# A change to a kernel

A Trainium2 kernel in raw Bass. Each change is traced through the code before it is run; then its result is given, and at the end why.

## The inputs

The reference program's inputs, by name, type and shape:

~~~text
x: float32 [32, 128, 512]
ctx_512: float32 [32, 128, 128]
g_xattn: float32 [1]
g_ffn: float32 [1]
L0_ffn_Wg1: float32 [8, 512]
L0_ffn_Wg2: float32 [8, 8]
L0_ffn_Wup: float32 [8, 256, 512]
L0_ffn_bup: float32 [8, 256]
L0_ffn_Wdown: float32 [8, 512, 256]
L0_ffn_bdown: float32 [8, 512]
~~~

## The kernel

This version passes the check below. Parts that the changes do not touch are left out, as marked.

~~~python
import concourse.bass as bass
from concourse import mybir
from contextlib import ExitStack
F32 = mybir.dt.float32
F32R = mybir.dt.float32r
BF16 = mybir.dt.bfloat16
I32 = mybir.dt.int32
U32 = mybir.dt.uint32
ALU = mybir.AluOpType
ACT = mybir.ActivationFunctionType
X_AXIS = mybir.AxisListType.X
P = 128
B, S, D = 32, 128, 512
KV, G, HD = 8, 4, 16
H = KV * G
E, HE = 8, 256
DC, HC = D // P, HE // P
PAIRS = KV // 2
ROWS32 = 2 * HD
HALF = G * P
SEG = tuple(range(10, B + 1, 2))
GAP = SEG[1] - SEG[0]
LEVELS = len(SEG)
STAGES = LEVELS + 1
GROUPS = STAGES * E
KNOWN = 4
SURE = (KNOWN + 1) * E
PAIR = 2 * E
PAD = 64
REGION = B * S + P
ROWS = E * REGION
TILES = 2 * B + E - 1
EARLY = 2 * SEG[0] - (E - 1)
MIDDLE = 2 * SEG[KNOWN - 1]
PARTS = ((0, MIDDLE), (MIDDLE, TILES))
LATE = B - 4
WCHUNK = 512
WCOLS = E * (DC * HE + HC * D)
DOWN0 = E * DC * HE
EPS = 1e-5
TAB0 = 24
SPIN_FIRST = 10
SPIN_NEXT = 4
UP = 12582912.0
O_LOAD, O_NORM, O_S, O_ST, O_OUT, O_GATE, O_ROUTE, O_SLOT = range(8)
STEPS = B + O_SLOT
SOLO = B - 1 + O_GATE
YRING = 5
RRING = 5
LAG = 9
RING = 4
LOADS = 4
def valid(b, n=B):
    return not isinstance(b, int) or 0 <= b < n
def wait(eng, sem, value):
    if not isinstance(value, int) or value > 0:
        eng.wait_ge(sem, value)
def pipeline(step, steps, unroll):
    for s in range(steps):
        step(s, s % unroll)
def tiles_through(n):
    return 2 * n + E - 1
def level_of(m):
    return next(n for n in SEG if m < n)
def beside(s, j):
    return j % 2 == 1 and (s == O_S or (s == O_ST and j < 2))
def mix_steps():
    out, at = [], 0
    for m in range(B):
        at = max(at, 10 * (tiles_through(level_of(m)) + LAG))
        out.append(at // 10)
        at += 14
    return out
MIX = mix_steps()
TSTEPS = MIX[-1] + 8
def mixed_at(s):
    return [m for m in range(B) if MIX[m] == s]
def block_kernel(nc, x_d, ctx_d, gx_d, gf_d, wg1_d, wg2_d, w_d, bup_d, bdn_d, out_d):
    slots_d = nc.dram_tensor("slots", (ROWS, D), F32, kind="Internal").ap()
    y_d = nc.dram_tensor("expert_out", (TILES * P, D), F32, kind="Internal").ap()
    x2_d = nc.dram_tensor("x2_scratch", (B, S, D), F32, kind="Internal").ap()
    top = ExitStack()
    with top:
        def sb(name, shape, dt, stack=top):
            return stack.enter_context(nc.sbuf_tensor(name, shape, dt))
        def sem(name):
            return top.enter_context(nc.semaphore(name))
# ... lines 88 to 101 left out
        z_s = [sb(f"z_s{i}", [P, D], F32, p12) for i in range(RING)]
# ... lines 103 to 129 left out
        before = sb("before", [P, P], BF16, p1)
# ... lines 131 to 165 left out
        p1.close()
        p2 = ExitStack()
        bup = sb("bup", [P, E * HE], F32, p2)
        zh = [sb(f"zh{i}", [P, D], F32R, p2) for i in range(2)]
        zl = [sb(f"zl{i}", [P, D], F32R, p2) for i in range(2)]
        u_sb = [sb(f"u_sb{i}", [P, HE], F32, p2) for i in range(2)]
        t_sb = [sb(f"t_sb{i}", [P, HE], F32, p2) for i in range(2)]
        hh = [sb(f"hh{i}", [P, HE], F32R, p2) for i in range(2)]
        hl = [sb(f"hl{i}", [P, HE], F32R, p2) for i in range(2)]
        y_sb = [sb(f"y_sb{i}", [P, D], F32, p2) for i in range(2)]
        bdn = sb("bdn", [P, E * D], F32, p2)
        r_in = [sb("r_in0", [P, D], F32, p2)]
        pt = ExitStack()
        low = sb("low", [P, GROUPS], F32, pt)
        from_slot = sb("from_slot", [P, LEVELS * PAIR], F32, pt)
        back = sb("back", [P, LEVELS * PAIR], F32, pt)
        back_by = sb("back_by", [P, LEVELS * PAIR], F32, pt)
        shift = sb("shift", [P, 2 * B], F32, pt)
        newest = [sb(f"newest{i}", [P, PAD + GROUPS], F32, pt) for i in range(2)]
        cells = sb("cells", [P, (LEVELS - 1) * 2 * GAP * PAIR], F32, pt)
        pt.close()
        r_in += [sb(f"r_in{i}", [P, D], F32, p2) for i in range(1, RRING)]
        y1 = [sb(f"y1_{i}", [P, D], F32, p2) for i in range(YRING)]
        y2 = [sb(f"y2_{i}", [P, D], F32, p2) for i in range(YRING)]
        p2.close()
        p12.close()
        s_ps = top.enter_context(nc.psum_tensor("s_ps", [P, 2 * HALF], F32))
        st_ps = top.enter_context(nc.psum_tensor("st_ps", [P, 2 * HALF], F32))
        bank_q, bank_a, bank_b, bank_c = (top.enter_context(nc.psum_tensor(f"bank_{n}", [P, 512], F32)) for n in "qabc")
        bank = [s_ps[:, 0:512], s_ps[:, 512:1024], st_ps[:, 0:512], st_ps[:, 512:1024],
                bank_q[:, :], bank_a[:, :], bank_b[:, :], bank_c[:, :]]
        const_ready = sem("const_ready")
        const_dma = sem("const_dma")
        gate_ready, spin_ready = sem("gate_ready"), sem("spin_ready")
        x_loaded = [sem(f"x_loaded{i}") for i in range(2)]
        c_loaded = [sem(f"c_loaded{i}") for i in range(2)]
        res_loaded = [sem(f"res_loaded{i}") for i in range(2)]
        w_loaded = sem("w_loaded")
        w_hi_done, w_lo_done = sem("w_hi_done"), sem("w_lo_done")
        n_stats, n_mv, n_ve, n_rs, n_done = (sem(f"n_{n}") for n in ("stats", "mv", "ve", "rs", "done"))
# ... lines 206 to 210 left out
        exp_done = [sem(f"exp_done{i}") for i in range(2)]
        pv_done, o_copied, on_done = sem("pv_done"), sem("o_copied"), sem("on_done")
        rden_done, att_done, res_done = (sem(n) for n in ("rden_done", "att_done", "res_done"))
        res_stored = [sem(f"res_stored{i}") for i in range(2)]
# ... lines 215 to 217 left out
            sem(n) for n in ("zt_done", "zt_copied", "lg1_done", "th_done", "lg2_done", "lg_copied"))
        top_done, idx_done, idxf_done, masks_done, m12_done, gap_done = (
            sem(n) for n in ("top_done", "idx_done", "idxf_done", "masks_done", "m12_done", "gap_done"))
        rank_done, pos_done, run_done, slot_done, sloti_done, slotall_done = (
            sem(n) for n in ("rank_done", "pos_done", "run_done", "slot_done", "sloti_done", "slotall_done"))
        scattered = [sem(f"scattered{i}") for i in range(RING)]
        bup_loaded, bdn_loaded, late_half, late_done = (
            sem(n) for n in ("bup_loaded", "bdn_loaded", "late_half", "late_done"))
        tab_step, zero_done, ends_done, pads_done, exp2_done, coef_step, rows_done = (
            sem(n) for n in ("tab_step", "zero_done", "ends_done", "pads_done", "exp2_done", "coef_step", "rows_done"))
        tab_in = [sem(f"tab_in{i}") for i in range(2)]
        tile_loaded = [sem(f"tile_loaded{i}") for i in range(RING)]
        ft_done, zh_done, zl_done, up_done, u_done, tanh_done, h_done = (
            sem(n) for n in ("ft_done", "zh_done", "zl_done", "up_done", "u_done", "tanh_done", "h_done"))
        ht_done, hh_done, hl_done, dn_done, y_done = (sem(n) for n in ("ht_done", "hh_done", "hl_done", "dn_done", "y_done"))
        y_stored = [sem(f"y_stored{i}") for i in range(2)]
        held = [sem(f"held{i}") for i in range(1)]
        y1_loaded = [sem(f"y1_loaded{i}") for i in range(YRING)]
        y2_loaded = [sem(f"y2_loaded{i}") for i in range(YRING)]
        r_loaded = [sem(f"r_loaded{i}") for i in range(RRING)]
        mix1, scaled, mix2 = sem("mix1"), sem("scaled"), sem("mix2")
        stored = [sem(f"stored{i}") for i in range(RRING)]
        def expert_of(eng, t):
            return eng.value_load(tab_e[0:1, bass.ds(t, 1)], min_val=0, max_val=E - 1)
        block = top.enter_context(nc.Block())
        def ring2(b, p, per=16):
            return (b - p) * (per // 2) + per
        def ring4(b, q, per):
            return (b - q) * (per // 4) + per
        def scattered_all(eng):
            for b in range(B - RING, B):
                eng.wait_ge(scattered[b % RING], ring4(b, b % RING, 32))
        @block.sync
        def _(sp):
            def first_tiles():
                for b in range(SEG[0] - RING, SEG[0]):
                    sp.wait_ge(scattered[b % RING], ring4(b, b % RING, 32))
                sp.wait_ge(tab_in[0], 32)
                for t in range(RING):
                    row = sp.value_load(tab_r[0:1, t:t + 1], min_val=0, max_val=ROWS - P)
                    sp.dma_start(z_s[t][:, :], slots_d[bass.ds(row, P), :]).then_inc(tile_loaded[t], 16)
            def step(s, u):
                if s == SOLO:
                    sp.wait_ge(pv_done, 2 * B)
                    sp.wait_ge(on_done, 2 * B)
                    sp.dma_start(bdn[:, :], bdn_d.to_broadcast([P, E * D])).then_inc(bdn_loaded, 16)
                b, p = s - O_LOAD, (u - O_LOAD) % 2
                if valid(b):
                    wait(sp, n_done, b - 1)
                    sp.dma_start(x_in[p][:, :], x_d[bass.ds(b, 1), :, :].rearrange("a s d -> (a s) d")).then_inc(x_loaded[p], 16)
                    wait(sp, kt_done, b - 1)
                    wait(sp, v_done, b - 1)
                    sp.dma_start(c_in[p][:, :], ctx_d[bass.ds(b, 1), :, :].rearrange("a s d -> (a s) d")).then_inc(c_loaded[p], 16)
                b, p = s - O_OUT, (u - O_OUT) % 2
                if valid(b):
                    wait(sp, z_done, b - 1)
                    wait(sp, res_stored[p], ring2(b - 2, p))
                    sp.dma_start(x_res[p][:, :], x_d[bass.ds(b, 1), :, :].rearrange("a s d -> (a s) d")).then_inc(res_loaded[p], 16)
                b = s - O_LOAD
                if valid(b):
                    wait(sp, w_lo_done, b)
                    sp.dma_start(wst[:, :], w_d[bass.ds(b, 1), :, :].rearrange("a p n -> (a p) n")).then_inc(w_loaded, 16)
                b, p = s - O_GATE, (u - O_GATE) % 2
                if valid(b):
                    sp.wait_ge(res_done, b + 1)
                    sp.dma_start(x2_d[bass.ds(b, 1), :, :].rearrange("a s d -> (a s) d"), x_res[p][:, :]).then_inc(res_stored[p], 16)
                if s == SOLO - 2:
                    sp.wait_ge(w_lo_done, B)
# ... lines 286 to 292 left out
            def load_residual(m):
                wait(sp, stored[m % RRING], 16 * (m // RRING))
                sp.dma_start(r_in[m % RRING][:, :], x2_d[m:m + 1, :, :].rearrange("a s d -> (a s) d")
                             ).then_inc(r_loaded[m % RRING], 16)
            def store_mixed(m):
                if m < LATE:
                    sp.wait_ge(mix2, m + 1)
                else:
                    sp.wait_ge(late_done, m - LATE + 1)
                sp.dma_start(out_d[m:m + 1, :, :].rearrange("a s d -> (a s) d"), r_in[m % RRING][:, :]
                             ).then_inc(stored[m % RRING], 16)
            def load_tile(n):
                sp.wait_ge(ft_done, n - RING + 1)
                row = sp.value_load(tab_r[0:1, n:n + 1], min_val=0, max_val=ROWS - P)
                sp.dma_start(z_s[n % RING][:, :], slots_d[bass.ds(row, P), :]).then_inc(tile_loaded[n % RING], 16)
            for n in range(RING, RING + 3):
                load_tile(n)
            for s in range(TSTEPS):
                t, p = s - 4, s % 2
                if valid(t, TILES):
                    sp.wait_ge(y_done, t + 1)
                    sp.dma_start(y_d[t * P:(t + 1) * P, :], y_sb[p][:, :]).then_inc(y_stored[p], 16)
                if s == EARLY - 3:
                    scattered_all(sp)
                    sp.wait_ge(pads_done, 16 * E)
                if 4 <= s < EARLY + RING - 3:
                    load_tile(s + 3)
                if s == 6:
                    sp.wait_ge(ends_done, 1)
                    sp.wait_ge(zero_done, 1)
                    _, found = nc.values_load_multi_w_load_instructions(
                        ends[0:1, :], engines=[mybir.EngineType.SP], min_val=0, max_val=ROWS - P,
                        skip_runtime_bounds_check_because="an expert's rows end within its region")
                if 6 <= s < 6 + E // 2:
                    for row in found[2 * (s - 6):2 * (s - 5)]:
                        sp.dma_start(slots_d[bass.ds(row, P), :], r_in[0][:, :]).then_inc(pads_done, 16)
                if 20 <= s < 20 + RRING:
                    if s == 20:
# ... lines 331 to 333 left out
                        for b in range(B - 2, B):
                            sp.wait_ge(res_stored[b % 2], ring2(b, b % 2))
                    load_residual(s - 20)
                for m in mixed_at(s - 3):
# ... lines 338 to 341 left out
            for q in range(RRING):
                sp.wait_ge(stored[q], 16 * len(range(q, B, RRING)))
        @block.gpsimd
        def _(pool):
            g = nc.gpsimd
            def hold(i, n):
                wait(pool, held[i], n)
                g.tensor_tensor(tock[:, i:i + 1], tick[:, :], tick[:, :], ALU.mult).then_inc(held[i], 1)
# ... lines 350 to 383 left out
            def step_of(ins):
                link[0] += 1
                ins.then_inc(tab_step, 1)
            def then(ins):
                step_of(ins)
                pool.wait_ge(tab_step, link[0])
            def tiles_up(caps, counts):
                then(g.tensor_scalar(caps, counts, 1.0 / P, 0.5 - 0.5 / P, ALU.mult, ALU.add))
                then(g.tensor_scalar(caps, caps, UP, None, ALU.add))
                then(g.tensor_scalar(caps, caps, -UP, None, ALU.add))
# ... lines 394 to 409 left out
            def add_up(t, n, down):
                while n > down:
                    n //= 2
                    then(g.tensor_tensor(t[..., 0:n], t[..., 0:n], t[..., n:2 * n], ALU.add))
            def sum_step(i, far, n):
                then(g.tensor_tensor(scan[1 - i][:, PAD:PAD + n], scan[i][:, PAD:PAD + n],
                                     scan[i][:, PAD - far:PAD + n - far], ALU.add))
            def highest_yet(a, b, pad, n, far):
                while far < n:
                    here, there = a[:, pad:pad + n], b[:, pad:pad + n]
                    then(g.tensor_tensor(there, a[:, pad - far:pad + n - far], here, ALU.subtract))
                    then(g.tensor_scalar(there, there, 0.0, None, ALU.max))
                    then(g.tensor_tensor(there, there, here, ALU.add))
                    a, b, far = b, a, 2 * far
                return a[:, pad:pad + n]
# ... lines 425 to 478 left out
            def by_stage(t, lo=0, hi=STAGES):
                return t[:, lo * E:hi * E].rearrange("p (j e) -> p j e", e=E)
            def bases(n):
                return filled[:, 0:E].unsqueeze(1).to_broadcast([P, n, E])
# ... lines 483 to 495 left out
            def pairs_of(t):
                return t[:, :].rearrange("p (j e c) -> p j e c", e=E, c=2)
            def ways_back():
                step_of(g.tensor_copy(pairs_of(from_slot)[:, :, :, 0], bases(LEVELS)))
                then(g.tensor_scalar(pairs_of(from_slot)[:, :, :, 1], by_stage(cap, 0, LEVELS), float(P), None, ALU.mult))
                step_of(g.tensor_copy(pairs_of(back)[:, :, :, 0], by_stage(low, 0, LEVELS)))
                step_of(g.tensor_copy(pairs_of(back)[:, :, :, 1], by_stage(row0, 1)))
                then(g.tensor_tensor(pairs_of(from_slot)[:, :, :, 1], pairs_of(from_slot)[:, :, :, 1], bases(LEVELS),
                                     ALU.add))
                then(g.tensor_tensor(back_by[:, 1:LEVELS * PAIR], back[:, 1:LEVELS * PAIR],
                                     back[:, 0:LEVELS * PAIR - 1], ALU.subtract))
                then(g.tensor_copy(back_by[:, :].rearrange("p (j c) -> p j c", c=PAIR)[:, :, 0],
                                   back[:, :].rearrange("p (j c) -> p j c", c=PAIR)[:, :, 0]))
            def rows_of(lo, hi):
                first, last = (SEG[lo - 1] if lo else 0), SEG[hi - 1]
                nj, each = hi - lo, 2 * (last - first) // (hi - lo)
                cols = slice(2 * first, 2 * last)
                c = cells[:, 0:nj * each * PAIR].rearrange("p (j n c) -> p j n c", j=nj, c=PAIR)
                def per_level(t):
                    return (t[:, lo * PAIR:hi * PAIR].rearrange("p (j c) -> p j c", c=PAIR).unsqueeze(2)
                            .to_broadcast([P, nj, each, PAIR]))
                then(g.tensor_tensor(
                    c, slot_all[:, cols].rearrange("p (j n) -> p j n", j=nj).unsqueeze(3).to_broadcast(
                        [P, nj, each, PAIR]), per_level(from_slot), ALU.subtract))
                then(g.tensor_scalar(c, c, 0.0, None, ALU.is_ge))
                then(g.tensor_tensor(c, c, per_level(back_by), ALU.mult))
                add_up(c, PAIR, 1)
                then(g.tensor_tensor(shift[:, cols].rearrange("p (j n) -> p j n", j=nj),
                                     slot_all[:, cols].rearrange("p (j n) -> p j n", j=nj), c[:, :, :, 0],
                                     ALU.subtract))
                g.tensor_copy(rows_all[:, cols], shift[:, cols]).then_inc(rows_done, 1)
            def step(s, u):
# ... lines 528 to 531 left out
                def weight_rest(b):
                    pool.wait_ge(w_hi_done, b + 1)
                    g.tensor_tensor(w_lo[:, bass.ds(b * WCHUNK, WCHUNK)], wst[:, :],
                                    w_hi[:, bass.ds(b * WCHUNK, WCHUNK)].bitcast(F32),
                                    ALU.subtract).then_inc(w_lo_done, 1)
                if valid(b1) and s > O_OUT:
                    pool.wait_ge(nm_lo, min(b3 + 1, B))
                    weight_rest(b1)
                if valid(b5):
                    pool.wait_ge(res_loaded[p5_], ring2(b5, p5_))
                    pool.wait_ge(att_done, 2 * b5 + 2)
                    g.tensor_tensor(x_res[p5_][:, :], x_res[p5_][:, :], z[q5][:, :], ALU.add).then_inc(res_done, 1)
# ... lines 544 to 565 left out
                if valid(b7):
                    pool.wait_ge(sloti_done, b7 + 1)
                    hold(0, b7)
                    for j in range(2):
                        g.indirect_dma_start(
                            out=slots_d, out_offset=bass.IndirectOffsetOnAxis(ap=slot_i[q7][:, j:j + 1], axis=0),
                            in_=z[q7][:, :], in_offset=None).then_inc(scattered[q7], 16)
                if s == SOLO:
                    pool.wait_ge(st_done[1], 2 * B)
                    pool.wait_ge(on_done, 2 * B)
                    g.memset(r_in[0][:, :], 0.0).then_inc(zero_done, 1)
            pipeline(step, STEPS, RING)
            pool.wait_ge(run_done, B)
            for n in range(11):
                table(1, n)
            pool.wait_ge(slotall_done, B)
            scattered_all(pool)
            for b in range(B - 2, B):
                pool.wait_ge(res_stored[b % 2], ring2(b, b % 2))
            newest_tiles()
            ways_back()
            rows_of(0, 1)
            rows_of(1, LEVELS)
            def stored_through(n):
                for p in range(2):
                    pool.wait_ge(y_stored[p], ring2(n - 1 - (n - 1 - p) % 2, p))
            def gather(m, n):
                for j, (y, done, read) in enumerate(((y2, y2_loaded, mix1), (y1, y1_loaded, mix2))):
                    if m - YRING < LATE:
                        wait(pool, read, m - YRING + 1)
                    else:
                        pool.wait_ge(late_done, m - YRING - LATE + 1)
                    g.indirect_dma_start(out=y[m % YRING][:, :], out_offset=None,
                                         in_=y_d[0:tiles_through(n) * P, :],
                                         in_offset=bass.IndirectOffsetOnAxis(
                                             ap=rows_all[:, 2 * m + 1 - j:2 * m + 2 - j], axis=0)
                                         ).then_inc(done[m % YRING], 16)
            for s in range(TSTEPS):
                for m in mixed_at(s - 2):
                    if m >= LATE:
                        continue
                    pool.wait_ge(r_loaded[m % RRING], 16 * (m // RRING + 1))
                    pool.wait_ge(mix1, m + 1)
                    pool.wait_ge(h_done, min(s - 1, TILES))
                    g.tensor_tensor(r_in[m % RRING][:, :], r_in[m % RRING][:, :], y1[m % YRING][:, :],
                                    ALU.add).then_inc(mix2, 1)
# ... lines 612 to 618 left out
        def _(act):
# ... lines 620 to 627 left out
            def gate_tanh(b):
                act.wait_ge(lg1_done, b + 1)
                wait(act, lg2_done, b)
                a.activation(th_sb[:, :], bank_c[0:E, S:2 * S], ACT.Tanh).then_inc(th_done, 1)
            def gate_rows(b):
                act.wait_ge(zt_done, b + 1)
                wait(act, lg1_done, b)
                a.activation(z_t[:, :], bank_c[:, :], ACT.Copy).then_inc(zt_copied, 1)
            def finished_rows(b, q, p):
                act.wait_ge(o_shift, b + 1)
                a.activation(z[q][:, :], x_res[p][:, :], ACT.Identity, bias=shift_o[:, 0:1],
                             scale=rs_o[:, 0:1]).then_inc(z_done, 1)
            def step(s, u):
# ... lines 641 to 645 left out
                def exps(b, half, i):
                    act.wait_ge(st_done[half], 2 * b + i + 1)
                    if i == 0:
                        wait(act, pv_done, 2 * b + half - 1)
                    out = probs[:, :].rearrange("t (h k j n) -> t h k j n", h=2, k=2, j=2)[:, half, :, i, :]
                    a.activation(out, st_ps[:, :].rearrange("t (k n) -> t k n", k=2), ACT.Exp,
                                 scale=HD ** -0.5).then_inc(exp_done[half], 1)
                def o_out(b, grp):
                    act.wait_ge(pv_done, 2 * b + grp + 1)
                    wait(act, on_done, 2 * b + grp)
                    a.activation(o_sb[:, :], bank_a[:, :], ACT.Copy).then_inc(o_copied, 1)
                def queries_and_keys():
                    act.wait_ge(kt_done, b1 + 1)
                    wait(act, st_done[1], 2 * (b1 - 4) + 2)
                    for i in range(2):
                        a.activation(k_t[r1][:, i * P:(i + 1) * P], bank_c[:, 0:P], ACT.Copy,
                                     scale=parity[:, i:i + 1]).then_inc(kt_copied, 1)
                    act.wait_ge(qt_done, b1 + 1)
                    a.activation(q_t[r1][:, :], bank_q[:, :], ACT.Copy).then_inc(qt_copied, 1)
                def weight_chunk():
                    if valid(s):
                        act.wait_ge(w_loaded, 16 * (s + 1))
                        a.activation(w_hi[:, bass.ds(s * WCHUNK, WCHUNK)], wst[:, :],
                                     ACT.Copy).then_inc(w_hi_done, 1)
# ... lines 670 to 685 left out
                if valid(b1):
                    act.wait_ge(c_loaded[p1_], ring2(b1, p1_))
                    wait(act, pv_done, 2 * (b1 - 3))
                    a.activation(v_aug[r1][:, :].rearrange("p (k c) -> p k c", c=32)[:, :, 0:HD],
                                 c_in[p1_][:, :].rearrange("p (k d) -> p k d", d=HD), ACT.Copy,
# ... lines 691 to 707 left out
            def hidden(t):
                p = t % 2
                act.wait_ge(ht_done, t + 1)
                wait(act, dn_done, t - 1)
                a.activation(hh[p][:, :], bank[4 + p][:, 0:HE], ACT.Copy).then_inc(hh_done, 1)
            def tile_rows(t):
                p = t % 2
                act.wait_ge(ft_done, t + 1)
                wait(act, up_done, t - 1)
                a.activation(zh[p][:, :], bank[p][:, :], ACT.Copy).then_inc(zh_done, 1)
                n = t + RING
                if n < TILES:
# ... lines 720 to 729 left out
            def tile_tanh(t):
                p = t % 2
                act.wait_ge(u_done, t + 1)
                wait(act, ht_done, t - 1)
                a.activation(t_sb[p][:, :], u_sb[p][:, :], ACT.Tanh, scale=0.5).then_inc(tanh_done, 1)
# ... lines 735 to 778 left out
        def _(dve):
            v = nc.vector
            def constants():
                dve.wait_ge(const_ready, 20)
                dve.wait_ge(parity_done, 2)
                v.tensor_reduce(parity[:, 1:2], tooth[:, :], X_AXIS, ALU.add).then_inc(parity_done, 1)
                dve.wait_ge(parity_done, 3)
                v.tensor_scalar(parity[:, 0:1], parity[:, 1:2], -1.0, 1.0, ALU.mult, ALU.add).then_inc(parity_done, 1)
                dve.wait_ge(parity_done, 4)
                for i in range(2):
                    v.tensor_copy(pick[i][:, :], parity[:, i:i + 1].to_broadcast([P, P])).then_inc(pick_done, 1)
            def weights_sum(b, grp):
                o = bank_b[:, :].rearrange("p (g k c) -> p g k c", g=G, c=32)
                dve.wait_ge(on_done, 2 * b + grp + 1)
                v.reciprocal(rden[:, :].rearrange("p (g k) -> p g k", g=G), o[:, :, :, HD]).then_inc(rden_done, 1)
            def attend(b, q, grp):
                o = bank_b[:, :].rearrange("p (g k c) -> p g k c", g=G, c=32)
                dve.wait_ge(rden_done, 2 * b + grp + 1)
                if grp == 0:
                    wait(dve, scattered[q], ring4(b - RING, q, 32))
                v.tensor_tensor(
                    z[q][:, :].rearrange("p (k g d) -> p g k d", g=G, d=HD)[:, :, 4 * grp:4 * grp + 4, :],
                    o[:, :, :, 0:HD],
                    rden[:, :].rearrange("p (g k) -> p g k", g=G).unsqueeze(3).to_broadcast([P, G, 4, HD]),
                    ALU.mult).then_inc(att_done, 1)
            link = [0]
            def then(ins):
                link[0] += 1
                ins.then_inc(coef_step, 1)
                dve.wait_ge(coef_step, link[0])
            def weights_of_choices(n):
                if n == 0:
                    dve.wait_ge(exp2_done, 1)
                    then(v.tensor_scalar(coef[0][:, :], egap[:, :], 1.0, None, ALU.add))
                if n == 1:
                    then(v.reciprocal(coef[0][:, :], coef[0][:, :]))
                if n == 2:
                    dve.wait_ge(gate_ready, 1)
                    then(v.tensor_scalar(coef[0][:, :], coef[0][:, :], gates[:, 1:2], None, ALU.mult))
                if n == 3:
                    v.tensor_tensor(coef[1][:, :], coef[0][:, :], egap[:, :], ALU.mult).then_inc(coef_step, 1)
            def both_masks(b, p):
                dve.wait_ge(masks_done, 2 * b + 2)
                v.tensor_tensor(m12[p][:, :], m1[p][:, :], m2[p][:, :], ALU.add).then_inc(m12_done, 1)
            def place(b, counts):
                dve.wait_ge(rank_done, b + 1)
                wait(dve, run_done, b)
                v.tensor_tensor(pos[:, :], counts[:, 0:E], filled[:, bass.ds(b * E, E)], ALU.add).then_inc(pos_done, 1)
                v.tensor_tensor(filled[:, bass.ds(b * E + E, E)], filled[:, bass.ds(b * E, E)],
                                counts[:, E:2 * E], ALU.add).then_inc(run_done, 1)
            def slots(b, p):
                dve.wait_ge(pos_done, b + 1)
                v.tensor_tensor_reduce(out=junk[:, 0:E], in0=m1[p][:, :], in1=pos[:, :], scale=1.0,
                                       scalar=0.0, op0=ALU.mult, op1=ALU.add,
                                       accum_out=slot_f[:, 0:1]).then_inc(slot_done, 1)
                v.tensor_tensor_reduce(out=junk[:, E:2 * E], in0=m2[p][:, :], in1=pos[:, :], scale=1.0,
                                       scalar=0.0, op0=ALU.mult, op1=ALU.add,
                                       accum_out=slot_f[:, 1:2]).then_inc(slot_done, 1)
            def slots_out(b, q):
                dve.wait_ge(slot_done, 2 * b + 2)
                v.tensor_copy(slot_i[q][:, :], slot_f[:, :]).then_inc(sloti_done, 1)
                v.tensor_copy(slot_all[:, bass.ds(b * 2, 2)], slot_f[:, :]).then_inc(slotall_done, 1)
            def logits(b, p, sums):
                dve.wait_ge(lg2_done, b + 1)
                v.tensor_copy(lg_sb[p][:, :], sums[:, 0:E]).then_inc(lg_copied, 1)
            def highest(b, p):
                dve.wait_ge(lg_copied, b + 1)
                v.max(top8[:, :], lg_sb[p][:, :]).then_inc(top_done, 1)
            def choices(b, p):
                dve.wait_ge(top_done, b + 1)
                v.tensor_scalar(gap_all[:, bass.ds(b, 1)], top8[:, 1:2], top8[:, 0:1], None,
                                ALU.subtract).then_inc(gap_done, 1)
                v.max_index(idx8[:, :], top8[:, :], lg_sb[p][:, :]).then_inc(idx_done, 1)
            def choices_out(b):
                dve.wait_ge(idx_done, b + 1)
                v.tensor_copy(idxf[:, :], idx8[:, 0:2]).then_inc(idxf_done, 1)
            def masks(b, p):
                dve.wait_ge(idxf_done, b + 1)
                v.tensor_scalar(m1[p][:, :], e_no[:, :], idxf[:, 0:1], None,
                                ALU.is_equal).then_inc(masks_done, 1)
                v.tensor_scalar(m2[p][:, :], e_no[:, :], idxf[:, 1:2], None,
                                ALU.is_equal).then_inc(masks_done, 1)
            def step(s, u):
# ... lines 862 to 869 left out
                def maxima(j):
                    half, i = j // 2, j % 2
                    src = st_ps if beside(s, j) else s_ps
                    dve.wait_ge(s_done, 4 * b2 + j + 1)
                    out = (nmax[p2_][:, :].rearrange("s (g k) -> s g k", g=G)[:, 2 * i:2 * i + 2, 4 * half:4 * half + 4]
                           .rearrange("s g (r c) -> s r g c", r=2))
                    v.tensor_reduce(out, src[:, :].rearrange("s (r g c t) -> s r g c t", r=2, g=2, c=2),
                                    X_AXIS, ALU.max, negate=True).then_inc(max_done, 1)
                def statistics():
                    dve.wait_ge(x_loaded[p0_], ring2(b0, p0_))
                    wait(dve, n_mv, b0)
                    v.bn_stats(st_n[:, :], x_in[p0_][:, :]).then_inc(n_stats, 1)
                    dve.wait_ge(n_stats, b0 + 1)
                    v.bn_aggr(mv_n[p0_][:, :], st_n[:, :]).then_inc(n_mv, 1)
# ... lines 884 to 905 left out
                if valid(b1):
                    dve.wait_ge(n_rs, b1 + 1)
                    wait(dve, qt_done, b1)
                    v.tensor_scalar(q_perm[:, :].rearrange("s (g k d) -> s k g d", g=G, d=HD),
                                    x_in[p1_][:, :].rearrange("s (k g d) -> s k g d", g=G, d=HD),
                                    mv_n[p1_][:, 0:1], rs_n[p1_][:, :], ALU.subtract, ALU.mult).then_inc(n_done, 1)
                if valid(b2):
                    maxima(1)
                if valid(b0) and s <= O_ST:
                    statistics()
                if valid(b7):
                    choices(b7, p7_)
                if valid(b7):
                    choices_out(b7)
                if valid(b7):
                    masks(b7, p7_)
                if valid(b5):
                    dve.wait_ge(res_done, b5 + 1)
                    v.bn_stats(st_o[:, :], x_res[p5_][:, :]).then_inc(o_stats, 1)
                if valid(b7):
                    both_masks(b7, p7_)
                if valid(b5):
                    dve.wait_ge(o_stats, b5 + 1)
                    wait(dve, o_shift, b5)
                    v.bn_aggr(mv_o[:, :], st_o[:, :]).then_inc(o_mv, 1)
                if valid(b2):
                    maxima(2)
                if valid(b7):
                    place(b7, bank_a)
                if valid(b4):
                    weights_sum(b4, 0)
                if valid(b7):
                    slots(b7, p7_)
                if valid(b4):
                    attend(b4, q4, 0)
                if valid(b7):
                    slots_out(b7, q7)
                if valid(b2):
                    maxima(3)
            pipeline(step, SOLO, RING)
            expert = {}
            def experts(t):
                if valid(t, TILES) and t not in expert:
                    dve.wait_ge(tab_in[0 if t < MIDDLE else 1], 32)
                    last = min(t + LOADS, MIDDLE if t < MIDDLE else TILES)
                    _, found = nc.values_load_multi_w_load_instructions(
                        tab_e[0:1, t:last], engines=[mybir.EngineType.DVE], min_val=0, max_val=E - 1,
                        skip_runtime_bounds_check_because="an entry counts the true ones of E comparisons, less one")
                    expert.update(zip(range(t, last), found))
            def hidden_rest(t):
                p = t % 2
                dve.wait_ge(hh_done, t + 1)
                wait(dve, dn_done, t - 1)
                v.tensor_tensor(hl[p][:, :], bank[4 + p][:, 0:HE], hh[p][:, :].bitcast(F32),
                                ALU.subtract).then_inc(hl_done, 1)
            def rows_rest(t):
                p = t % 2
                dve.wait_ge(zh_done, t + 1)
                wait(dve, up_done, t - 1)
                v.tensor_tensor(zl[p][:, :], bank[p][:, :], zh[p][:, :].bitcast(F32),
                                ALU.subtract).then_inc(zl_done, 1)
            def biased(t):
                p = t % 2
                if t == 0:
                    dve.wait_ge(bup_loaded, 16)
                dve.wait_ge(up_done, t + 1)
                wait(dve, tanh_done, t - 1)
                v.tensor_tensor(u_sb[p][:, :], bank[2 + p][:, 0:HE], bup[:, bass.ds(expert[t] * HE, HE)],
                                ALU.add).then_inc(u_done, 1)
            def out_rows(t):
                p = t % 2
                if t == 0:
                    dve.wait_ge(bdn_loaded, 16)
                dve.wait_ge(dn_done, t + 1)
                wait(dve, y_stored[p], ring2(t - 2, p))
                v.scalar_tensor_tensor(y_sb[p][:, :], bank[4 + p][:, :], 0.5, bdn[:, bass.ds(expert[t] * D, D)],
                                       ALU.mult, ALU.add).then_inc(y_done, 1)
            def gated(t):
                p = t % 2
                dve.wait_ge(tanh_done, t + 1)
                wait(dve, ht_done, t - 1)
                v.scalar_tensor_tensor(t_sb[p][:, :], t_sb[p][:, :], 1.0, u_sb[p][:, :], ALU.add,
                                       ALU.mult).then_inc(h_done, 1)
            def mixed_late(m):
                i, y, r = m - LATE, m % YRING, m % RRING
                dve.wait_ge(r_loaded[r], 16 * (m // RRING + 1))
                dve.wait_ge(y2_loaded[y], 16 * (m // YRING + 1))
                v.scalar_tensor_tensor(r_in[r][:, :], y2[y][:, :], coef[1][:, m:m + 1], r_in[r][:, :],
                                       ALU.mult, ALU.add).then_inc(late_half, 1)
                dve.wait_ge(late_half, i + 1)
                dve.wait_ge(y1_loaded[y], 16 * (m // YRING + 1))
                v.scalar_tensor_tensor(r_in[r][:, :], y1[y][:, :], coef[0][:, m:m + 1], r_in[r][:, :],
                                       ALU.mult, ALU.add).then_inc(late_done, 1)
            def tile_step(s):
                if valid(s - 3, TILES):
                    hidden_rest(s - 3)
                if valid(s - 1, TILES):
                    rows_rest(s - 1)
                if valid(s - 2, TILES):
                    biased(s - 2)
                if valid(s - 4, TILES):
# ... lines 1007 to 1084 left out
        def _(pe):
            t_ = nc.tensor
            def turn_over(n):
                for _ in range(n):
                    t_.matmul(bank_a[:, :], spin[:, 0:P], spin[:, :], start=True, stop=True)
# ... lines 1090 to 1093 left out
            def gate_first(b, half):
                if b == 0 and half == 0:
                    pe.wait_ge(const_dma, 64)
                if half == 0:
                    pe.wait_ge(zt_copied, b + 1)
                tokens = slice(half * S // 2, (half + 1) * S // 2)
                for c in range(DC):
                    last = t_.matmul(bank_c[0:E, S:2 * S][:, tokens], wg1[:, c * E:(c + 1) * E],
                                     z_t[:, P * c:P * c + P][:, tokens], start=(c == 0), stop=(c == DC - 1))
                if half == 1:
                    last.then_inc(lg1_done, 1)
            def gate_second(b, sums):
                pe.wait_ge(th_done, b + 1)
                t_.matmul(sums[:, 0:E], th_sb[:, :], wg2[:, :], start=True, stop=True).then_inc(lg2_done, 1)
            def rank(b, p, counts):
                pe.wait_ge(m12_done, b + 1)
                t_.matmul(counts[:, 0:E], before[:, :], m12[p][:, :], start=True, stop=True)
                t_.matmul(counts[:, E:2 * E], ones_b[:, :], m12[p][:, :], start=True,
                          stop=True).then_inc(rank_done, 1)
            def rows_back(b, grp):
                pe.wait_ge(o_copied, 2 * b + grp + 1)
                for g_ in range(G):
                    last = t_.transpose(bank_b[:, P * g_:P * g_ + P], o_sb[:, S * g_:S * g_ + S], ident_f[:, :])
                last.then_inc(on_done, 1)
            def gate_rows(q):
                for c in range(DC):
                    last = t_.transpose(bank_c[:, P * c:P * c + P], z[q][:, P * c:P * c + P], ident_f[:, :])
                last.then_inc(zt_done, 1)
            def step(s, u):
# ... lines 1123 to 1129 left out
                def weighted_sum(b, r, grp):
                    pe.wait_ge(exp_done[grp], 2 * b + 2)
                    pe.wait_ge(v_done, b + 1)
                    wait(pe, o_copied, 2 * b + grp)
                    for j in range(4):
                        k = 4 * grp + j
                        last = t_.matmul(bank_a[32 * j:32 * j + 32, :], v_aug[r][:, 32 * k:32 * k + 32],
                                         probs[:, k * G * S:(k + 1) * G * S], start=True, stop=True,
                                         tile_position=(0, 32 * j))
                    last.then_inc(pv_done, 1)
                def scores(j):
                    half, i = j // 2, j % 2
                    b, r, p = (b4, r4, p4_) if half == 0 else (b3, r3, p3_)
                    over = 1 - half
                    out = st_ps if beside(s, j) else s_ps
                    def part(gg):
                        for rr in range(2):
                            row, g_ = ROWS32 * (2 * half + rr), 2 * i + gg
                            last = t_.matmul(out[:, HALF * rr + 2 * P * gg:HALF * rr + 2 * P * (gg + 1)],
                                             q_t[r2][row:row + ROWS32, P * g_:P * (g_ + 1)],
                                             k_t[r2][row:row + ROWS32, :], start=True, stop=True,
                                             tile_position=(row, 0))
                        return last
                    if valid(b2):
                        if j == 0:
                            pe.wait_ge(qt_copied, b2 + 1)
                            pe.wait_ge(kt_copied, 2 * b2 + 2)
                        two = s == O_S or (s == O_ST and j < 3)
                        wait(pe, max_done, 4 * b2 + j - (1 if two else 0))
                        part(0)
                    if valid(b):
                        if s == O_ST and j == 2:
                            pe.wait_ge(max_done, 4 * b2 + 2)
                        if i == 1:
                            pe.wait_ge(exp_done[over], 2 * b + 1)
                        elif over == 1:
                            pe.wait_ge(exp_done[0], 2 * b + 2)
                        elif valid(b - 1):
                            pe.wait_ge(exp_done[1], 2 * b)
                        if over == 0 and i == 0:
                            pe.wait_ge(nmt_copied, b + 1)
                        for rr in range(2):
                            row = ROWS32 * (2 * over + rr)
                            t_.matmul(st_ps[:, HALF * rr:HALF * (rr + 1)],
                                      k_t[r][row:row + ROWS32, P * i:P * (i + 1)],
                                      q_t[r][row:row + ROWS32, :], start=True, stop=False, tile_position=(row, 0))
                    if valid(b2):
                        part(1).then_inc(s_done, 1)
                    if valid(b):
                        for rr in range(2):
                            row = ROWS32 * (2 * over + rr)
                            last = t_.matmul(st_ps[:, HALF * rr:HALF * (rr + 1)], pick[i][row:row + ROWS32, :],
                                             nm_t[p][row:row + ROWS32, :], start=False, stop=True,
                                             tile_position=(row, 0))
                        last.then_inc(st_done[over], 1)
                scores(0)
                if valid(b7):
                    pe.wait_ge(o_copied, 2 * b5 + 2)
                    gate_second(b7, bank_a)
                if s == O_ST:
# ... lines 1190 to 1193 left out
                if valid(b6):
                    pe.wait_ge(z_done, b6 + 1)
                    pe.wait_ge(kt_copied, 2 * b2 + 2 if valid(b2) else 2 * B)
                    wait(pe, th_done, b6)
                    gate_rows(q6)
                if valid(b3):
                    pe.wait_ge(nm_lo, b3 + 1)
                    pe.wait_ge(qt_copied, b2 + 1 if valid(b2) else B)
                    for g_ in range(G):
                        last = t_.transpose(bank_q[:, :].bitcast(BF16)[:, P * g_:P * g_ + P],
                                            nm_parts[:, P * g_:P * g_ + P], ident_b[:, :])
                    last.then_inc(nmt_done, 1)
                scores(1)
                if O_S <= s < O_OUT:
                    turn_over(SPIN_NEXT // 2)
                if valid(b4):
                    if valid(b7):
                        pe.wait_ge(lg_copied, b7 + 1)
                    weighted_sum(b4, r4, 0)
                if valid(b6):
                    gate_first(b6, 0)
                scores(2)
                if valid(b7):
                    pe.wait_ge(o_copied, 2 * b4 + 1)
                    rank(b7, p7_, bank_a)
                if valid(b4):
                    if valid(b5):
                        pe.wait_ge(att_done, 2 * b5 + 2)
                    rows_back(b4, 0)
                if valid(b1):
                    pe.wait_ge(c_loaded[p1_], ring2(b1, p1_))
                    if valid(b6):
                        pe.wait_ge(zt_copied, b6 + 1)
                    elif valid(b2):
                        pe.wait_ge(kt_copied, 2 * b2 + 2)
                    t_.transpose(bank_c[:, 0:P], c_in[p1_][:, :], ident_f[:, :]).then_inc(kt_done, 1)
                    pe.wait_ge(n_done, b1 + 1)
                    if valid(b3):
                        pe.wait_ge(nmt_copied, b3 + 1)
                    elif valid(b2):
                        pe.wait_ge(qt_copied, b2 + 1)
                    for g_ in range(G):
                        last = t_.transpose(bank_q[:, P * g_:P * g_ + P], q_perm[:, P * g_:P * g_ + P], ident_f[:, :])
                    last.then_inc(qt_done, 1)
                    if s == O_NORM:
                        turn_over(SPIN_NEXT)
                    elif s == O_ST:
                        turn_over(SPIN_NEXT // 2)
                scores(3)
                if s == O_ST:
                    turn_over(SPIN_NEXT)
                if valid(b4):
                    if valid(b7):
                        pe.wait_ge(run_done, b7 + 1)
                    weighted_sum(b4, r4, 1)
                if valid(b6):
                    if valid(b1):
                        pe.wait_ge(kt_copied, 2 * b1 + 2)
                    gate_first(b6, 1)
            pipeline(step, SOLO, RING)
            expert = {}
            def tile_rows(t):
                p, r = t % 2, t % RING
                pe.wait_ge(tile_loaded[r], ring4(t, r, 16))
                for c in range(DC):
                    last = t_.transpose(bank[p][:, P * c:P * c + P], z_s[r][:, P * c:P * c + P], ident_f[:, :])
                last.then_inc(ft_done, 1)
            def hidden(t):
                p = t % 2
                pe.wait_ge(h_done, t + 1)
                wait(pe, y_done, t - 1)
                for c in range(HC):
                    last = t_.transpose(bank[4 + p][:, P * c:P * c + P], t_sb[p][:, P * c:P * c + P], ident_f[:, :])
                last.then_inc(ht_done, 1)
            def up(t):
                p = t % 2
                pe.wait_ge(zl_done, t + 1)
                o = bank[2 + p][:, 0:HE]
                for c in range(DC):
                    cols = bass.ds(expert[t] * (DC * HE) + c * HE, HE)
                    t_.matmul(o, zh[p][:, P * c:P * c + P], w_hi[:, cols], start=(c == 0), stop=False)
                    t_.matmul(o, zh[p][:, P * c:P * c + P], w_lo[:, cols], start=False, stop=False)
                    last = t_.matmul(o, zl[p][:, P * c:P * c + P], w_hi[:, cols], start=False, stop=(c == DC - 1))
                last.then_inc(up_done, 1)
            def down(t):
                p = t % 2
                pe.wait_ge(hl_done, t + 1)
                o = bank[4 + p][:, :]
                for c in range(HC):
                    cols = bass.ds(expert[t] * (HC * D) + (DOWN0 + c * D), D)
                    t_.matmul(o, hh[p][:, P * c:P * c + P], w_hi[:, cols], start=(c == 0), stop=False)
                    t_.matmul(o, hh[p][:, P * c:P * c + P], w_lo[:, cols], start=False, stop=False)
                    last = t_.matmul(o, hl[p][:, P * c:P * c + P], w_hi[:, cols], start=False, stop=(c == HC - 1))
                last.then_inc(dn_done, 1)
            def experts(t):
                if valid(t, TILES):
                    if t == MIDDLE:
                        pe.wait_ge(tab_in[1], 32)
                    expert[t] = expert_of(pe, t)
            def tile_step(s):
                experts(s - 2)
                if valid(s - 1, TILES):
                    tile_rows(s - 1)
                if valid(s - 3, TILES):
                    hidden(s - 3)
                if valid(s - 2, TILES):
                    up(s - 2)
                if valid(s - 3, TILES):
                    down(s - 3)
# ... lines 1303 to 1350 left out
_INS = ["x", "ctx_512", "g_xattn", "g_ffn", "wg1", "wg2", "w", "bup", "bdn"]
def kernel(x, ctx_512, g_xattn, g_ffn, L0_ffn_Wg1, L0_ffn_Wg2, L0_ffn_Wup, L0_ffn_bup, L0_ffn_Wdown, L0_ffn_bdown):
# ... lines 1353 to 1369 left out
    for name in _INS:
        a = np.ascontiguousarray(data[name])
        arrays[f"in_{name}"] = a
        args.append(nc.dram_tensor(f"in_{name}", a.shape, mybir.dt.from_np(a.dtype), kind="ExternalInput").ap())
    out = nc.dram_tensor("out", (B, S, D), F32, kind="ExternalOutput").ap()
# ... lines 1375 to 1378 left out
~~~

## The check

Each version is built for the chip and then run in the instruction-level simulator with its race detector on. The run must end, and the outputs must be finite and agree with the reference within bounds. A version can fail by a data race, a semaphore race, a deadlock, NaN or inf, wrong values, a read of memory that it has not written, or a refusal by the build. The simulator fills memory that was never written with NaN and refuses most reads of bytes that still belong to an earlier tile.

## Change 1, to the kernel above

~~~diff
--- before.py
+++ after.py
@@ -34,6 +34,8 @@
 MIDDLE = 2 * SEG[KNOWN - 1]
 PARTS = ((0, MIDDLE), (MIDDLE, TILES))
 LATE = B - 4
+YBUF = 3
+OWN = TILES - 2
 WCHUNK = 512
 WCOLS = E * (DC * HE + HC * D)
 DOWN0 = E * DC * HE
@@ -187,6 +189,7 @@
         r_in += [sb(f"r_in{i}", [P, D], F32, p2) for i in range(1, RRING)]
         y1 = [sb(f"y1_{i}", [P, D], F32, p2) for i in range(YRING)]
         y2 = [sb(f"y2_{i}", [P, D], F32, p2) for i in range(YRING)]
+        y_sb += [sb(f"y_sb{i}", [P, D], F32, p2) for i in range(2, YBUF)]
         p2.close()
         p12.close()
         s_ps = top.enter_context(nc.psum_tensor("s_ps", [P, 2 * HALF], F32))
@@ -230,7 +233,7 @@
         ft_done, zh_done, zl_done, up_done, u_done, tanh_done, h_done = (
             sem(n) for n in ("ft_done", "zh_done", "zl_done", "up_done", "u_done", "tanh_done", "h_done"))
         ht_done, hh_done, hl_done, dn_done, y_done = (sem(n) for n in ("ht_done", "hh_done", "hl_done", "dn_done", "y_done"))
-        y_stored = [sem(f"y_stored{i}") for i in range(2)]
+        y_stored = [sem(f"y_stored{i}") for i in range(YBUF + TILES - OWN)]
         held = [sem(f"held{i}") for i in range(1)]
         y1_loaded = [sem(f"y1_loaded{i}") for i in range(YRING)]
         y2_loaded = [sem(f"y2_loaded{i}") for i in range(YRING)]
@@ -239,6 +242,10 @@
         stored = [sem(f"stored{i}") for i in range(RRING)]
         def expert_of(eng, t):
             return eng.value_load(tab_e[0:1, bass.ds(t, 1)], min_val=0, max_val=E - 1)
+        def out_of(t):
+            return y_sb[t % YBUF] if t < OWN else z_s[(t + 1) % RING]
+        def store_of(t):
+            return t % YBUF if t < OWN else YBUF + t - OWN
         block = top.enter_context(nc.Block())
         def ring2(b, p, per=16):
             return (b - p) * (per // 2) + per
@@ -308,10 +315,10 @@
             for n in range(RING, RING + 3):
                 load_tile(n)
             for s in range(TSTEPS):
-                t, p = s - 4, s % 2
+                t = s - 4
                 if valid(t, TILES):
                     sp.wait_ge(y_done, t + 1)
-                    sp.dma_start(y_d[t * P:(t + 1) * P, :], y_sb[p][:, :]).then_inc(y_stored[p], 16)
+                    sp.dma_start(y_d[t * P:(t + 1) * P, :], out_of(t)[:, :]).then_inc(y_stored[store_of(t)], 16)
                 if s == EARLY - 3:
                     scattered_all(sp)
                     sp.wait_ge(pads_done, 16 * E)
@@ -587,8 +594,10 @@
             rows_of(0, 1)
             rows_of(1, LEVELS)
             def stored_through(n):
-                for p in range(2):
-                    pool.wait_ge(y_stored[p], ring2(n - 1 - (n - 1 - p) % 2, p))
+                for q in range(YBUF):
+                    pool.wait_ge(y_stored[q], 16 * len(range(q, min(n, OWN), YBUF)))
+                for t in range(OWN, n):
+                    pool.wait_ge(y_stored[store_of(t)], 16)
             def gather(m, n):
                 for j, (y, done, read) in enumerate(((y2, y2_loaded, mix1), (y1, y1_loaded, mix2))):
                     if m - YRING < LATE:
@@ -930,10 +939,10 @@
                     v.bn_aggr(mv_o[:, :], st_o[:, :]).then_inc(o_mv, 1)
                 if valid(b2):
                     maxima(2)
+                if valid(b4):
+                    weights_sum(b4, 0)
                 if valid(b7):
                     place(b7, bank_a)
-                if valid(b4):
-                    weights_sum(b4, 0)
                 if valid(b7):
                     slots(b7, p7_)
                 if valid(b4):
@@ -977,8 +986,9 @@
                 if t == 0:
                     dve.wait_ge(bdn_loaded, 16)
                 dve.wait_ge(dn_done, t + 1)
-                wait(dve, y_stored[p], ring2(t - 2, p))
-                v.scalar_tensor_tensor(y_sb[p][:, :], bank[4 + p][:, :], 0.5, bdn[:, bass.ds(expert[t] * D, D)],
+                if YBUF <= t < OWN:
+                    dve.wait_ge(y_stored[t % YBUF], 16 * (t // YBUF))
+                v.scalar_tensor_tensor(out_of(t)[:, :], bank[4 + p][:, :], 0.5, bdn[:, bass.ds(expert[t] * D, D)],
                                        ALU.mult, ALU.add).then_inc(y_done, 1)
             def gated(t):
                 p = t % 2
@@ -1213,13 +1223,12 @@
                 if valid(b6):
                     gate_first(b6, 0)
                 scores(2)
-                if valid(b7):
-                    pe.wait_ge(o_copied, 2 * b4 + 1)
-                    rank(b7, p7_, bank_a)
                 if valid(b4):
                     if valid(b5):
                         pe.wait_ge(att_done, 2 * b5 + 2)
                     rows_back(b4, 0)
+                if valid(b7) and not valid(b1):
+                    rank(b7, p7_, bank_a)
                 if valid(b1):
                     pe.wait_ge(c_loaded[p1_], ring2(b1, p1_))
                     if valid(b6):
@@ -1227,6 +1236,8 @@
                     elif valid(b2):
                         pe.wait_ge(kt_copied, 2 * b2 + 2)
                     t_.transpose(bank_c[:, 0:P], c_in[p1_][:, :], ident_f[:, :]).then_inc(kt_done, 1)
+                    if valid(b7):
+                        rank(b7, p7_, bank_a)
                     pe.wait_ge(n_done, b1 + 1)
                     if valid(b3):
                         pe.wait_ge(nmt_copied, b3 + 1)
~~~

### Trace

1. The hunks, in order.
 - H1 adds YBUF = 3 and OWN = TILES - 2. TILES = 2*32+7 = 71, so OWN = 69.
 - H2 appends one more `y_sb`, [P, 512] F32 (2048 bytes per partition), after `y2` in `p2`.
 - H3 makes `y_stored` 3+2 = 5 semaphores, up from 2.
 - H4 adds `out_of(t)` and `store_of(t)`. The first names `y_sb[t % 3]`, or `z_s[(t+1) % 4]` for t of 69 and 70.
 - H5 has SP store from `out_of(t)` on `y_stored[store_of(t)]`, and drops the local `p`.
 - H6 makes Pool's `stored_through(n)` count per ring slot plus the two singles.
 - H7 has DVE run `weights_sum(b4, 0)` before `place(b7, bank_a)`.
 - H8 gives `out_rows` a new guard and a new output.
 - H9 moves PE's `rank` behind `rows_back(b4, 0)` and removes `wait_ge(o_copied, 2 * b4 + 1)`.
 - H10 puts `rank` after the `kt_done` transpose when b1 is valid.

2. Space for H2. The printed `p2` tiles come to bup 8192, zh 4096, zl 4096, u/t/hh/hl 8192, y_sb 4096, bdn 16384 and r_in0 2048, which is 47104. Adding r_in1..4 (8192), y1 (10240) and y2 (10240) gives 75776, and the new one makes 77824. The total of the persistent tiles is in lines 88 to 129, which are left out, so the whole sum cannot be formed. Growth is 2 KiB. `pt` is closed before r_in1 and holds 7136 bytes, below offset 55296, so the new tile at offset 75776 does not overlay it.

3. Does `y_sb[2]` cover phase-1 bytes that a DMA may still read? The `p1` list is in the left-out lines. The first write is `out_rows(2)`, behind `dn_done` 3, which follows all of PE's phase-1 instructions up to step 35. A late user such as an `x_res` store or a `z` scatter matters only if `p1` reaches offset 75776. The new tile is the topmost of `p2`, where overlap is least likely. The printed lines do not settle this; it stays a residual risk.

4. Ring slots by hand. t=0,1,2 use slots 0,1,2, where `YBUF <= t` is false, so there is no wait. At t=3 DVE waits `y_stored[0] >= 16*(3//3) = 16`, the store of tile 0. At t=35 (slot 2) it waits 16*11 = 176; earlier tiles on slot 2 are 2,5,...,32, eleven of them. At t=68 it waits 16*22 = 352; earlier tiles are 2,...,65, 22 of them. Each wait demands every earlier store of that slot in full. Can two stores share one semaphore in flight? The store of t+3 follows `sp.wait_ge(y_done, t + 1)` for that tile, which follows DVE's wait for all earlier ones. So only one is in flight, and partial increments of two DMAs cannot mix, the hazard that the Trainium skill's DMA page warns of.

5. The last two tiles. t=69 writes `z_s[70 % 4] = z_s[2]` and t=70 writes `z_s[71 % 4] = z_s[3]`. Input tiles sit in `z_s[t % 4]`: tile 70 is in slot 2 and tile 67 in slot 3. So `z_s[2]` is live until PE transposes tile 70. Is that finished when `out_rows(69)` writes? PE's `tile_step(71)` runs `tile_rows(70)`; `tile_step(72)` runs `down(69)`, whose last matmul raises `dn_done` to 70. DVE waits `dn_done, t + 1` = 70. The skill's TensorE page says matmuls start and complete in program order, so the transpose reads are over. DVE also has a direct chain at step 71: `rows_rest(70)` waits `zh_done` 71, and ACT raised it after `ft_done` 71. The slot is free by the time of the write.

6. Could a load land in those slots later? SP's `load_tile(s + 3)` stops at tile 16, since s < 13+4-3 = 14. ACT's loader has `n = t + RING` and `if n < TILES`, so the last is n=70, into slot 2, and PE waited on it through `tile_loaded[r]`. Tile 67 in slot 3 was read long before, and n=71 does not exist. The two outputs need no store guard because each slot is written once. Element type F32 and shape [P, 512] match `y_sb`, and both are SBUF, legal for DVE output and DMA source.

7. SP side. At s=73, t=69 waits `y_done` 70 and increments `y_stored[3]`; t=70 increments `y_stored[4]`. The loop's TSTEPS is MIX[-1]+8, far above 75, as MIX[-1] is at least 71+9. The dropped `p` has no printed reader in this loop; lines 331 to 333 and 338 to 341 are left out.

8. `stored_through`. For n=27, slots 0, 1, 2 wait 16*9 = 144 each, covering tiles 0..26. For n=67, len(range(0,67,3)) = 23 gives 368, and slots 1 and 2 wait 352 each. For n=71, min is 69, so each waits 16*23 = 368, and t=69, 70 wait 16 on semaphores 3 and 4. All 71 tiles are covered before `y_d[0:n*P]` is read, and no wait exceeds the count ever reached. Do the stores depend on Pool's gathers? `out_rows` itself waits on PE and SP only, as before, and `stored_through(n)` still waits for the stores of tiles 0 to n-1, so no cycle is added here.

9. PE order in H9 and H10. PE's printed pipeline has s from 0 to 35. With b4 = s-4 and b7 = s-7 as the stage constants indicate (the unpacking lines are left out), b7 valid means s>=7, so b4 = 3..31 is valid throughout. Rank overwrites `bank_a[:, 0:16]`, which ACT's `o_out(b4, 0)` reads. The removed wait was for that. `rows_back` begins with `pe.wait_ge(o_copied, 2 * b + grp + 1)` = 2*b4+1, the same value, and now precedes rank on the same queue. The bank is safe from a collision with ACT.

10. Is rank issued exactly once? For s=7..32, b1 = s-1 <= 31 is valid, so the second place runs. For s=33..35 b1 is invalid and the first runs. No step runs both or neither, and `rank_done` goes up once per b7. Later batches come from left-out lines with their own calls.

11. The next writer of `bank_a` is `weighted_sum(b4, 1)`, after `pe.wait_ge(run_done, b7 + 1)`, which follows both reads in `place`. The `turn_over` calls fall at s<O_OUT, before any b7. The kt transpose writes `bank_c`, so it shares no bank with rank.

12. Deadlock through H7? DVE now waits `on_done` 2*b4+1 before `rank_done`; PE gives `rows_back` first and then rank, so the orders agree. `rows_back` needs `att_done` 2*b5+2: the second `attend` of b5 is in the left-out part of DVE's step. If it sits before maxima(1), as the old PE wait needed it ahead of `weights_sum(b4, 0)`, it is also ahead of `place`. The only blocks swapped are those two.

13. Rank now also stands behind `c_loaded`; it already stood behind `zt_copied` b6+1, through `gate_first(b6, 0)`. ACT's `gate_rows` needs `zt_done` b6+1, given by PE before `scores(1)`, and `lg1_done` b6 from the previous step. `c_loaded` for b1 needs SP's step s-1: `kt_done`, `v_done` and `n_done` of earlier batches, all before this rank. SP's earlier waits for `res_done` and `w_lo_done` concern Pool steps whose `sloti_done` belongs to earlier ranks. No edge runs back from this step's `place`, as far as printed lines reach.

14. Same-engine hazards in H7. `weights_sum` overwrites `rden`, read by `attend(b5, 1)`. Its `on_done` wait follows PE's wait for `att_done` 2*b5+2, so that read is complete. `attend(b4, 0)` still waits `rden_done`, and `slots` still waits `pos_done`. `place` touches neither `rden` nor `bank_b`.

15. Weighing. No certain fault is found. The riskiest new access is `out_rows(69)` writing `z_s[2]` over tile 70's rows, closed by `dve.wait_ge(dn_done, t + 1)` behind PE's earlier `tile_rows(70)`. What remains open is the unseen SBUF total, and any phase-1 tile under `y_sb[2]`, which would be a build refusal or a data race. The forecast is a pass.

Verdict before the run: it passes the check (chance of passing: 84 in 100).

### Result

The version passed the check. It also gave the right result on a Trainium2 chip.

## Why change 1 passed

A near version failed with a semaphore race:

~~~text
SemaphoreRace: SP (I-1002) increments semaphore 200:y_stored0 from 368 to 384 and is not ordered after Pool (I-2554)'s wait for it >= 368, which can be met by SP (I-986) (incremented it to 368) and also by this update: on hardware the wait may pass after either.
~~~

From that version to this one:

~~~diff
--- before.py
+++ after.py
@@ -234,5 +234,5 @@
             sem(n) for n in ("ft_done", "zh_done", "zl_done", "up_done", "u_done", "tanh_done", "h_done"))
         ht_done, hh_done, hl_done, dn_done, y_done = (sem(n) for n in ("ht_done", "hh_done", "hl_done", "dn_done", "y_done"))
-        y_stored = [sem(f"y_stored{i}") for i in range(YBUF)]
+        y_stored = [sem(f"y_stored{i}") for i in range(YBUF + TILES - OWN)]
         held = [sem(f"held{i}") for i in range(1)]
         y1_loaded = [sem(f"y1_loaded{i}") for i in range(YRING)]
@@ -245,4 +245,6 @@
         def out_of(t):
             return y_sb[t % YBUF] if t < OWN else z_s[(t + 1) % RING]
+        def store_of(t):
+            return t % YBUF if t < OWN else YBUF + t - OWN
         block = top.enter_context(nc.Block())
         def ring2(b, p, per=16):
@@ -317,5 +319,5 @@
                 if valid(t, TILES):
                     sp.wait_ge(y_done, t + 1)
-                    sp.dma_start(y_d[t * P:(t + 1) * P, :], out_of(t)[:, :]).then_inc(y_stored[t % YBUF], 16)
+                    sp.dma_start(y_d[t * P:(t + 1) * P, :], out_of(t)[:, :]).then_inc(y_stored[store_of(t)], 16)
                 if s == EARLY - 3:
                     scattered_all(sp)
@@ -594,5 +596,7 @@
             def stored_through(n):
                 for q in range(YBUF):
-                    pool.wait_ge(y_stored[q], 16 * len(range(q, n, YBUF)))
+                    pool.wait_ge(y_stored[q], 16 * len(range(q, min(n, OWN), YBUF)))
+                for t in range(OWN, n):
+                    pool.wait_ge(y_stored[store_of(t)], 16)
             def gather(m, n):
                 for j, (y, done, read) in enumerate(((y2, y2_loaded, mix1), (y1, y1_loaded, mix2))):
~~~

The riskiest place is the count on `y_stored` once the last two tiles leave the ring. Tiles 69 and 70 write `z_s[2]` and `z_s[3]`, and the guard `if YBUF <= t < OWN` lets DVE skip the ring wait for them. In the ring, `dve.wait_ge(y_stored[t % YBUF], 16 * (t // YBUF))` makes the earlier store of a slot complete before the next tile, its `y_done` and its store.

The near version sent tile 69's store to `y_stored[t % YBUF]`, slot 0. `stored_through(67)` waits there for 16*23 = 368, which stands for tiles 0 to 66. Nothing made tile 66's store land before tile 69's was issued, and nothing ordered tile 69's store after Pool's wait, so the message's update "from 368 to 384" could also meet that wait. I-986 is likely tile 66's store and I-1002 tile 69's. The DMA page gives the same rule: increments of two DMAs in flight on one semaphore mix, so a wait can pass before the earlier data has landed.

Here `store_of` gives tiles 69 and 70 semaphores 3 and 4, one store each, and `min(n, OWN)` stops each ring count at 368. The reused buffer is safe too: `dve.wait_ge(dn_done, t + 1)` for tile 69 follows PE's in-order `tile_rows(70)`, the last reader of `z_s[2]`.

The trace in hindsight. The forecast was right. Step 4 decided it, showing one store in flight per ring semaphore; steps 5 and 6 closed the reuse of `z_s`. The recount agrees: 77824 bytes, 176 at tile 35, 352 at tile 68, 368 per slot at n=71. Step 6 noted that the last two tiles need no store guard, and step 8 counted their semaphores, but neither asked what sharing a ring semaphore without that guard would do, which is the near version's fault. Steps 3, 6, 12 and 13 rested partly on left-out lines: the phase-1 layout, ACT's loader, the second `attend`, and the step's remaining waits. The pass settles the doubts about space and about tiles under `y_sb[2]` for the check; the separate chip run gave the right result.

To carry over. When some stores leave a buffer ring and lose its reuse wait, check whether they still increment the ring's semaphore: another engine's wait there could be met by the unguarded store before the earlier one has landed.
